# A change to a kernel

A Trainium2 kernel in Tile for eight cores. Each change is traced through the code before it is run; then its result is given, and at the end why.

## The inputs

From the reference program:

~~~python
kernel_name = 'mk_seq_preln_d1_jaxref_r8_bc7deb'
~~~

The reference program's inputs, by name, type and shape, before any split over the cores:

~~~text
L0_attn_x: bfloat16 [2, 2048, 256]
L0_attn_Wq: bfloat16 [256, 2048]
L0_attn_Wk: bfloat16 [256, 2048]
L0_attn_Wv: bfloat16 [256, 2048]
L0_attn_Wo: bfloat16 [2048, 256]
L0_attn_betas: bfloat16 [1, 16, 1, 128]
L0_ffn_gate_w: bfloat16 [32, 256]
L0_ffn_gate_bias: bfloat16 [32]
L0_ffn_w1: bfloat16 [32, 256, 128]
L0_ffn_w2: bfloat16 [32, 128, 256]
L0_ffn_w3: bfloat16 [32, 256, 128]
L0_ffn_shared_gate: bfloat16 [256, 256]
L0_ffn_shared_up: bfloat16 [256, 256]
L0_ffn_shared_down: bfloat16 [256, 256]
~~~

## The kernel

This version passes the check below.

~~~python
import numpy as np
import concourse.bass as bass
from concourse import mybir
BF = mybir.dt.bfloat16
F32 = mybir.dt.float32
U32 = mybir.dt.uint32
F16 = mybir.dt.float16
U16 = mybir.dt.uint16
AF = mybir.ActivationFunctionType
OP = mybir.AluOpType
AX = mybir.AxisListType
ALL8 = ("core_a", "core_b", "hbm")
GROUPS = [list(range(8))]
NEG = -1.0e30
QS = 2.0 ** -7
def input_shard_spec():
    return {
        "L0_attn_Wq": (None, ALL8),
        "L0_attn_Wk": (None, ALL8),
        "L0_attn_Wv": (None, ALL8),
        "L0_attn_betas": (None, ALL8, None, None),
        "L0_ffn_w1": (ALL8, None, None),
        "L0_ffn_w2": (ALL8, None, None),
        "L0_ffn_w3": (ALL8, None, None),
    }
def _np_bf16(a):
    import ml_dtypes
    return np.ascontiguousarray(np.asarray(a, dtype=np.float32)).astype(ml_dtypes.bfloat16)
def _consts():
    p = np.arange(128)
    half = p // 64
    cols = {}
    cols["ident"] = np.eye(128)
    s = p % 64
    t = np.arange(64)
    cols["cmask"] = np.where(t[None, :] <= s[:, None], 0.0, NEG)
    ind = np.zeros((128, 4, 9))
    for b in range(4):
        seg = 2 * b + half
        ind[:, b, :] = (seg[:, None] < np.arange(9)[None, :])
    cols["ind"] = ind.reshape(128, 36)
    cols["ones"] = np.ones((128, 128))
    sg = p // 8
    cols["llt"] = (sg[:, None] < sg[None, :]).astype(np.float32)
    cols["ls"] = ((sg[:, None] == sg[None, :]) & (p[:, None] < p[None, :])).astype(np.float32)
    cols["leq"] = (sg[:, None] == sg[None, :]).astype(np.float32)
    order, off, arrs = {}, 0, []
    for k, v in cols.items():
        order[k] = (off, v.shape[1])
        off += v.shape[1]
        arrs.append(v)
    cb = _np_bf16(np.concatenate(arrs, 1))
    f = {}
    f["iota"] = np.broadcast_to(np.arange(64), (128, 64))
    f["identf"] = np.eye(128)
    f["selm"] = np.stack([(p == 0) | (p == 2), p == 1, (p == 0) | (p == 1), p == 2], 1).astype(np.float32)
    f["rowbase"] = np.broadcast_to(2048.0 - 64.0 * np.arange(32), (128, 32))
    ford, off, arrs = {}, 0, []
    for k, v in f.items():
        ford[k] = (off, v.shape[1])
        off += v.shape[1]
        arrs.append(np.asarray(v, np.float32))
    cf = np.ascontiguousarray(np.concatenate(arrs, 1).astype(np.float32))
    return cb, order, cf, ford
def kernel(tc, ins, outs):
    nc = tc.nc
    V, A, G, T = nc.vector, nc.scalar, nc.gpsimd, nc.tensor
    x = ins["L0_attn_x"]
    out = outs[0]
    cb_np, cbo, cf_np, cfo = _consts()
    cb_d = nc.inline_tensor(cb_np, name="cst_bf")
    cf_d = nc.inline_tensor(cf_np, name="cst_f")
    pid = nc.partition_id()
    import contextlib
    es = contextlib.ExitStack()
    with es:
        P = es.enter_context(tc.tile_pool(name="persist", bufs=1))
        W = es.enter_context(tc.tile_pool(name="work", bufs=2))
        XP = es.enter_context(tc.tile_pool(name="xp", bufs=2))
        W1 = es.enter_context(tc.tile_pool(name="workp", bufs=1))
        PX = es.enter_context(tc.tile_pool(name="psx", bufs=1, space=bass.MemoryType.PSUM))
        P2 = es.enter_context(tc.tile_pool(name="ps2", bufs=2, space=bass.MemoryType.PSUM))
        def pp(shape, dt=F32):
            return P2.tile(shape, dt, name="pp", tag="pp")
        def pb(shape, dt=F32):
            return PX.tile(shape, dt, name="pb", tag="pb")
        def pq_r(shape, dt=F32):
            return PX.tile(shape, dt, name="pq", tag="pq")
        xown = [P.tile([128, 256], BF, name=f"xown{r}") for r in range(4)]
        xod = nc.dram_tensor("xod", [4, 128, 256], BF)
        def load_x(r):
            b, o = r // 2, (r % 2) * 1024
            nc.sync.dma_start(
                out=xod[r:r + 1, :, :].rearrange("a (s u) d -> s a u d", u=8),
                in_=x[b, o:o + 1024, :].rearrange("(s c u) d -> s c u d", c=8, u=8)[:, bass.ds(pid, 1), :, :],
            )
            nc.sync.dma_start(out=xown[r][:], in_=xod[r, :, :])
        xln = [P.tile([128, 256], BF, name=f"xln{r}") for r in range(4)]
        def load_xln(r):
            b, o = r // 2, (r % 2) * 1024
            nc.sync.dma_start(
                out=xln[r][:],
                in_=x[b, o:o + 1024, :].rearrange("(c p) d -> c p d", c=8)[bass.ds(pid, 1), :, :].rearrange("c p d -> (c p) d"),
            )
        load_xln(0)
        cb = P.tile([128, cb_np.shape[1]], BF, name="cb")
        nc.scalar.dma_start(out=cb[:], in_=cb_d[:, :])
        cf = P.tile([128, cf_np.shape[1]], F32, name="cf")
        nc.scalar.dma_start(out=cf[:], in_=cf_d[:, :])
        def C(k, a=None, b=None):
            o, n = cbo[k]
            return cb[:, o + (a or 0): o + (n if b is None else b)]
        def CF(k):
            o, n = cfo[k]
            return cf[:, o:o + n]
        def loadw(name, view, shape, eng):
            t = P.tile(shape, BF, name=name)
            eng.dma_start(out=t[:], in_=view)
            return t
        wq = loadw("wq", ins["L0_attn_Wq"][:, :].rearrange("(c p) f -> p c f", p=128), [128, 2, 256], nc.sync)
        wk = loadw("wk", ins["L0_attn_Wk"][:, :].rearrange("(c p) f -> p c f", p=128), [128, 2, 256], nc.scalar)
        wv = loadw("wv", ins["L0_attn_Wv"][:, :].rearrange("(c p) f -> p c f", p=128), [128, 2, 256], nc.sync)
        bet_in = P.tile([128, 256], BF, name="bet_in")
        nc.scalar.dma_start(out=bet_in[:], in_=ins["L0_attn_betas"].rearrange("a h b v -> (a b) (h v)").broadcast_to([128, 256]))
        for r in range(1, 4):
            load_xln(r)
        wo = loadw("wo", ins["L0_attn_Wo"][:, :].rearrange("(h p) f -> p h f", p=128), [128, 16, 256], nc.sync)
        w1 = loadw("w1", ins["L0_ffn_w1"].rearrange("e (c p) f -> p e c f", p=128), [128, 4, 2, 128], nc.sync)
        w3 = loadw("w3", ins["L0_ffn_w3"].rearrange("e (c p) f -> p e c f", p=128), [128, 4, 2, 128], nc.sync)
        w2 = loadw("w2", ins["L0_ffn_w2"].rearrange("e f d -> f e d"), [128, 4, 256], nc.sync)
        sg = loadw("sg", ins["L0_ffn_shared_gate"].rearrange("(c p) f -> p c f", p=128), [128, 2, 256], nc.sync)
        su = loadw("su", ins["L0_ffn_shared_up"].rearrange("(c p) f -> p c f", p=128), [128, 2, 256], nc.sync)
        sd = loadw("sd", ins["L0_ffn_shared_down"].rearrange("(c p) f -> p c f", p=128), [128, 2, 256], nc.sync)
        gwr = loadw("gwr", ins["L0_ffn_gate_w"][:, :], [32, 256], nc.sync)
        gbias = P.tile([128, 32], BF, name="gbias")
        nc.sync.dma_start(out=gbias[:], in_=ins["L0_ffn_gate_bias"].rearrange("(a e) -> a e", a=1).broadcast_to([128, 32]))
        ident = C("ident")
        ident16_ = P.tile([128, 128], F16, name="ident16")
        V.tensor_copy(ident16_[:], ident)
        ident16 = ident16_[:]
        nhalf = P.tile([128, 1], F32, name="nhalf")
        V.memset(nhalf[:], -0.5)
        def ln_stats(src, small):
            st = W.tile([128, 6], F32, name=small + "st")
            V.bn_stats(st[:], src)
            mv = W.tile([128, 2], F32, name=small + "mv")
            V.bn_aggr(mv[:], st[:])
            ve = W.tile([128, 1], F32, name=small + "ve")
            V.tensor_scalar(ve[:], mv[:, 1:2], 1e-5, None, OP.add)
            rs = W.tile([128, 1], F32, name=small + "rs")
            G.tensor_tensor(rs[:], ve[:], nhalf[:], OP.pow)
            return mv, rs
        identf = CF("identf")
        selm = CF("selm")
        PAY = 644
        xg_ = [XP.tile([128, 8, PAY], U16, name="xnT") for r in range(4)]
        for r in range(4):
            mine = W.tile([128, PAY], U16, name="mine", bufs=4)
            tp = pp([128, 2, 128], BF)
            for c in range(2):
                T.transpose(tp[:, c, :], xln[r][:, c * 128:(c + 1) * 128], ident)
            V.tensor_copy(mine[:, 0:256].bitcast(BF).rearrange("p (c t) -> p c t", c=2), tp[:])
            mv, rs = ln_stats(xln[r][:], "l1")
            bc = pp([128, 2, 128])
            T.matmul(bc[:, 1, :], mv[:, 0:1].broadcast_to([128, 128]), identf, start=True, stop=True, skip_group_check=True)
            T.matmul(bc[:, 0, :], rs[:].broadcast_to([128, 128]), identf, start=False, stop=True, skip_group_check=True)
            mh = W.tile([128, 128], F16, name="mh")
            V.tensor_scalar(mh[:], bc[:, 1, :], -1.0, None, OP.mult)
            ml = W.tile([128, 128], F32, name="ml")
            V.tensor_tensor(ml[:], bc[:, 1, :], mh[:], OP.add)
            V.tensor_scalar(ml[:], ml[:], selm[:, 1:2], -1.0, OP.mult, OP.mult)
            V.scalar_tensor_tensor(mine[:, 512:640].bitcast(F16), mh[:], selm[:, 0:1], ml[:], OP.mult, OP.add)
            A.copy(mine[:, 256:512].bitcast(F32), bc[:, 0, :])
            A.copy(mine[:, 640:642].bitcast(F32), rs[:])
            V.memset(mine[:, 642:644], 0)
            with tc.collective(replica_groups=GROUPS, shared_outs=[xg_[r][:]], sems=1, stream="ln") as cc:
                inc = cc.remote_dma_broadcast_einops(xg_[r][:], mine[:], remote_sem=cc.sems[0], repeat="R p f -> S p R f")
                cc.wait_inc(cc.sems[0], inc, acquire=[xg_[r][:]])
        wqs = P.tile([128, 2, 256], BF, name="wqs")
        V.tensor_scalar(wqs[:], wq[:], QS, None, OP.mult)
        cst = {}
        for nm, w in (("k", wk), ("q", wqs), ("v", wv)):
            cs = pp([128, 256])
            for c in range(2):
                T.matmul(cs[:], C("ones"), w[:, c, :], start=(c == 0), stop=(c == 1))
            ch_ = W.tile([128, 256], F16, name="csh")
            A.copy(ch_[:], cs[:])
            cl = W.tile([128, 256], F32, name="csl")
            V.tensor_tensor(cl[:], cs[:], ch_[:], OP.subtract)
            V.tensor_scalar(cl[:], cl[:], selm[:, 3:4], None, OP.mult)
            t = P.tile([128, 256], F16, name="cst" + nm)
            V.scalar_tensor_tensor(t[:], ch_[:], selm[:, 2:3], cl[:], OP.mult, OP.add)
            cst[nm] = t
        for r in range(4):
            load_x(r)
        iotaf = P.tile([128, 64, 16], BF, name="iotaf")
        G.tensor_copy(iotaf[:], CF("iota").unsqueeze(2).broadcast_to([128, 64, 16]))
        ones16 = P.tile([128, 2], F16, name="ones16")
        V.memset(ones16[:], 1.0)
        beta = P.tile([128, 256], F32, name="beta")
        beta1 = P.tile([128, 256], F32, name="beta1")
        bt = W.tile([128, 256], F32, name="bt")
        A.activation(bt[:], bet_in[:], AF.Tanh, scale=0.5)
        V.tensor_scalar(beta[:], bt[:], 0.5, 0.5, OP.mult, OP.add)
        V.tensor_scalar(beta1[:], bt[:], -0.5, 0.5, OP.mult, OP.add)
        NP = 2
        Az = [P.tile([128, 2, 128], BF, name=f"az{i}") for i in range(3)]
        Bz = [P.tile([128, 2, 128], F16, name=f"bz{i}") for i in range(3)]
        Pd = [P.tile([128, 8, 128], F16, name=f"pd{i}") for i in range(NP)]
        for t in Bz + Pd:
            G.memset(t[:], 0.0)
        for t in Az:
            V.tensor_copy(t[:], ident.unsqueeze(1).broadcast_to([128, 2, 128]))
        mst = PX.tile([128, 2, 2, 128], F32, name="mst")
        zero = W.tile([128, 512], BF, name="e", bufs=3)
        G.memset(zero[:], 0.0)
        T.matmul(mst[:].rearrange("p a b c -> p (a b c)"), zero[:, 0:128], zero[:], start=True, stop=False, skip_group_check=True)
        qbias = P.tile([128, 1], F32, name="qbias")
        V.memset(qbias[:], float(np.log(QS)))
        gwT = P.tile([128, 2, 32], F32, name="gwT")
        tpg = pp([128, 2, 32], BF)
        for c in range(2):
            T.transpose(tpg[:, c, :], gwr[:, c * 128:(c + 1) * 128], ident[0:32, 0:32])
        V.tensor_copy(gwT[:], tpg[:])
        onesf = W.tile([128, 128], F32, name="xn")
        V.memset(onesf[:], 1.0)
        cg_ = pp([128, 32])
        for c in range(2):
            T.matmul(cg_[:], onesf[:], gwT[:, c, :], start=(c == 0), stop=(c == 1))
        cgw = P.tile([128, 32], F32, name="cgw")
        V.tensor_copy(cgw[:], cg_[:])
        scale = float(128 ** -0.5)
        cmask8 = C("cmask").unsqueeze(1).broadcast_to([128, 8, 64])
        ds = [dict() for _ in range(8)]
        zcar = {}
        Mbf = {}
        snds = {}
        def prepA(ch, d):
            r, hf = ch // 2, ch % 2
            xr = xg_[r]
            hs4 = slice(hf * 4, hf * 4 + 4)
            mov = lambda c: xr[:, hs4, c * 128:(c + 1) * 128].bitcast(BF)
            movm = xr[:, hs4, 512:640].bitcast(F16)
            rbc = xr[:, hs4, 256:512].bitcast(F32)
            raw = W.tile([128, 2, 2, 512], F32, name="raw")
            sig = W.tile([128, 2, 2, 512], BF, name="sig", bufs=3)
            def project(kq, w, cs):
                for h in range(2):
                    hs = slice(h * 128, (h + 1) * 128)
                    pq = pp([128, 4, 128])
                    for c in range(2):
                        T.matmul(pq[:], w[:, c, hs], mov(c), start=(c == 0), stop=False)
                    T.matmul(pq[:], cs[:, hs], movm, start=False, stop=True)
                    rw_ = raw[:, kq, h, :]
                    V.tensor_tensor(rw_.rearrange("p (a b) -> p a b", a=4), pq[:], rbc, OP.mult)
                    e = W.tile([128, 512], BF, name="e", bufs=3)
                    if kq == 0:
                        A.activation(e[:], rw_, AF.Exp)
                        V.tensor_scalar(e[:], e[:], 1.0, None, OP.min)
                        V.scalar_tensor_tensor(sig[:, kq, h, :], rw_, 0.0, e[:], OP.max, OP.add)
                    else:
                        rl = W.tile([128, 512], BF, name="rl")
                        A.activation(e[:], rw_, AF.Exp, bias=qbias[:], scale=1.0 / QS)
                        A.activation(rl[:], rw_, AF.Relu)
                        V.tensor_scalar(e[:], e[:], QS, None, OP.min)
                        G.tensor_tensor(sig[:, kq, h, :], rl[:], e[:], OP.add)
            project(0, wk, cst["k"])
            yield
            project(1, wqs, cst["q"])
            d["sig"] = sig
            yield
            v32 = W.tile([128, 4, 256], F32, name="v32", bufs=1)
            for j in range(4):
                R = hf * 4 + j
                pv = pp([128, 256])
                for c in range(2):
                    T.matmul(pv[:], xr[:, R, c * 128:(c + 1) * 128].bitcast(BF), wv[:, c, :], start=(c == 0), stop=False)
                T.matmul(pv[:], xr[:, R, 512:640].bitcast(F16), cst["v"][:], start=False, stop=True)
                A.activation(v32[:, j], pv[:], AF.Copy, scale=xr[:, R, 640:642].bitcast(F32))
            vb = W.tile([128, 4, 2, 128], F16, name="vb", bufs=3)
            vd32 = W.tile([128, 4, 256], F32, name="vd32", bufs=1)
            vdh = W.tile([128, 4, 256], F16, name="vdh")
            vdl = W.tile([128, 4, 256], F16, name="vdl")
            bc4 = lambda t: t[:].unsqueeze(1).broadcast_to([128, 2, 256])
            for g in range(2):
                js = slice(2 * g, 2 * g + 2)
                G.tensor_tensor(vd32[:, js], v32[:, js], bc4(beta1), OP.mult)
                G.tensor_copy(vdh[:, js], vd32[:, js])
                G.tensor_tensor(vdl[:, js], vd32[:, js], vdh[:, js], OP.subtract)
                G.tensor_tensor(vb[:, js].rearrange("p j h v -> p j (h v)"), v32[:, js], bc4(beta), OP.mult)
            d["vb"] = vb
            d["raw"], d["vdh"], d["vdl"] = raw, vdh, vdl
            yield
        def prepB(ch, d):
            b = ch // 4
            raw, sig, vdh, vdl = d["raw"], d["sig"], d["vdh"], d["vdl"]
            S = pb([128, 8, 64])
            T.matmul(S[:], ident, cmask8, start=True, stop=False, skip_group_check=True)
            for j in range(4):
                for h in range(2):
                    for sgm in range(2):
                        t0 = j * 128 + sgm * 64
                        T.matmul(S[sgm * 64:(sgm + 1) * 64, j * 2 + h, :], raw[:, 1, h, t0:t0 + 64], raw[:, 0, h, t0:t0 + 64],
                                 start=False, stop=True, skip_group_check=True)
            mx = W.tile([128, 8], F32, name="mx")
            V.tensor_reduce(mx[:], S[:], AX.X, OP.max)
            D = W.tile([128, 8, 64], F32, name="D")
            V.tensor_tensor(D[:], S[:], mx[:].unsqueeze(2).broadcast_to([128, 8, 64]), OP.subtract)
            pd = Pd[ch % NP]
            for g in range(2):
                sl = slice(g * 64, (g + 1) * 64)
                A.activation(pd[sl, :, sl], D[sl], AF.Exp, scale=scale / QS)
            yield
            skn = W.tile([128, 4, 2, 128], BF, name="skn")
            tp = pb([128, 4, 2, 128], BF)
            for j in range(4):
                for h in range(2):
                    T.transpose(tp[:, j, h, :], sig[:, 0, h, j * 128:(j + 1) * 128], ident)
            A.copy(skn[:], tp[:])
            d["skn"] = skn
            zp = pb([128, 2, 9])
            first = True
            for h in range(2):
                for j in range(4):
                    T.matmul(zp[:, h, :], skn[:, j, h, :], C("ind", 9 * j, 9 * j + 9), start=first, stop=(j == 3), skip_group_check=True)
                    first = False
            zf = W.tile([128, 2, 9], F32, name="zf")
            if ch % 4 == 0:
                V.tensor_scalar(zf[:], zp[:], 1.0 / 128, None, OP.add)
            else:
                V.tensor_tensor(zf[:], zp[:], zcar[b][:, :, 8:9].broadcast_to([128, 2, 9]), OP.add)
            zcar[b] = zf
            zb = W.tile([128, 2, 2, 9], BF, name="zb")
            V.tensor_scalar(zb[:, 0], zf[:], -1.0, None, OP.mult)
            V.tensor_copy(zb[:, 1], zf[:])
            dns = pb([128, 32])
            dn = dns[:, 0:32].rearrange("p (j a b s) -> p j a b s", j=4, a=2, b=2)
            first = True
            for j in range(4):
                for kq in range(2):
                    for h in range(2):
                        T.matmul(dn[:, j, kq, h, :], sig[:, kq, h, j * 128:(j + 1) * 128], zb[:, kq, h, 2 * j:2 * j + 2],
                                 start=first, stop=True, skip_group_check=True)
                        first = False
            rden = W.tile([128, 4, 2, 2], F32, name="rden", bufs=3)
            for g in range(2):
                sl = slice(g * 64, (g + 1) * 64)
                V.reciprocal(rden[sl].rearrange("p j a b -> p (j a b)"), dn[sl].rearrange("p j a b s -> p (j a b) s")[:, :, g])
            d["rden"] = rden
            yield
            ptp = pb([128, 8, 128], F16)
            for i in range(8):
                T.transpose(ptp[:, i, :], pd[:, i, :], ident16)
            pt = W.tile([128, 8, 128], F16, name="pt")
            A.copy(pt[:], ptp[:])
            dns = pb([128, 16])
            for i in range(8):
                T.matmul(dns[:, 2 * i:2 * i + 2], pt[:, i, :], ones16[:], start=(i == 0), stop=True, skip_group_check=True)
            rsm = W.tile([128, 8], F32, name="rsm")
            V.reciprocal(rsm[:], dns[:, 0:16:2])
            yield
            ad = W.tile([128, 4, 2, 128], F32, name="ad", bufs=3)
            for g in range(2):
                pv = pb([128, 2, 2, 128])
                for jj in range(2):
                    for h in range(2):
                        j = 2 * g + jj
                        T.matmul(pv[:, jj, h, :], pt[:, j * 2 + h, :], vdh[:, j, h * 128:(h + 1) * 128], start=(jj == 0 and h == 0), stop=False, skip_group_check=True)
                        T.matmul(pv[:, jj, h, :], pt[:, j * 2 + h, :], vdl[:, j, h * 128:(h + 1) * 128], start=False, stop=True, skip_group_check=True)
                for i in range(4):
                    A.activation(ad[:, 2 * g + i // 2, i % 2, :], pv[:, i // 2, i % 2, :], AF.Copy, scale=rsm[:, 4 * g + i:4 * g + i + 1])
            d["ad"] = ad
            yield
        st_ = {}
        def stage1(n):
            ch, j = n // 4, n % 4
            d = ds[ch]
            sig, skn, rden = d["sig"], d["skn"], d["rden"]
            tk = slice(j * 128, (j + 1) * 128)
            c1 = PX.tile([128, 512], F32, name="c1")
            gb = c1[:, 0:256].rearrange("p (h a t) -> p h a t", h=2, a=2)
            sp = c1[:, 256:512].rearrange("p (h t) -> p h t", h=2)
            first = True
            for h in range(2):
                T.matmul(gb[:, h, 0, :], sig[:, 0, h, tk], sig[:, 0, h, j * 128:j * 128 + 64], start=first, stop=True, skip_group_check=True)
                first = False
                T.matmul(gb[:, h, 1, :], sig[:, 0, h, tk], sig[:, 1, h, j * 128 + 64:j * 128 + 128], start=False, stop=True, skip_group_check=True)
            az, bz = Az[n % 3], Bz[n % 3]
            V.tensor_tensor(az[64:128, :, 0:64], gb[64:128, :, 0, :], rden[64:128, j, 0, :].unsqueeze(2).broadcast_to([64, 2, 64]), OP.mult)
            A.copy(bz[0:64, :, 64:128], gb[0:64, :, 1, :])
            St = W.tile([128, 2, 128], BF, name="St", bufs=3)
            for h in range(2):
                T.matmul(sp[:, h, :], az[:, h, :], skn[:, j, h, :], start=False, stop=True, skip_group_check=True)
            A.copy(St[:], sp)
            st_[n] = dict(St=St, bz=bz)
        def stage2(n):
            ch, j = n // 4, n % 4
            b, blk = n // 16, n % 16
            d, t = ds[ch], st_[n]
            sig, vb, rden = d["sig"], d["vb"], d["rden"]
            tk = slice(j * 128, (j + 1) * 128)
            E = W.tile([128, 2, 128], F16, name="E", bufs=3)
            xa = P2.tile([128, 2, 2, 128], F32, name="xa", tag="xa")
            X, am = xa[:, 0], xa[:, 1]
            mb = W.tile([128, 2, 128], BF, name="mb") if blk < 15 else None
            if blk == 0:
                V.tensor_copy(E[:], vb[:, j])
            else:
                for h in range(2):
                    T.matmul(X[:, h, :], sig[:, 0, h, tk], Mbf[b][:, h, :], start=(h == 0), stop=True, skip_group_check=True)
            for h in range(2):
                if blk > 0:
                    V.scalar_tensor_tensor(E[:, h, :], X[:, h, :], rden[:, j, 0, h:h + 1], vb[:, j, h, :], OP.mult, OP.add)
                if blk < 15:
                    T.matmul(mst[:, b, h, :], t["St"][:, h, :], E[:, h, :], start=False, stop=True, skip_group_check=True)
                    A.copy(mb[:, h, :], mst[:, b, h, :])
            if blk > 0:
                for h in range(2):
                    T.matmul(am[:, h, :], sig[:, 1, h, tk], Mbf[b][:, h, :], start=False, stop=False, skip_group_check=True)
            for h in range(2):
                T.matmul(am[:, h, :], t["bz"][:, h, :], E[:, h, :], start=(blk == 0 and h == 0), stop=True, skip_group_check=True)
            if blk < 15:
                Mbf[b] = mb
            t["X"], t["am"] = X, am
        def stage3(n):
            ch, j = n // 4, n % 4
            r, hf = ch // 2, ch % 2
            d, t = ds[ch], st_.pop(n)
            X, am, ad, rden = t["X"], t["am"], d["ad"], d["rden"]
            if n % 8 == 0:
                snds[r] = W.tile([128, 2, 16, 2, 64], F16, name="snd")
            snd = snds[r]
            at = W.tile([128, 2, 128], F32, name="at", bufs=3)
            for h in range(2):
                V.scalar_tensor_tensor(at[:, h, :], am[:, h, :], rden[:, j, 1, h:h + 1], ad[:, j, h, :], OP.mult, OP.add)
            for h in range(2):
                T.transpose(X[:, h, :], at[:, h, :], identf)
            sb = hf * 8 + 2 * j
            aTv = X.rearrange("p h (s t) -> p s h t", s=2)
            A.copy(snd[:, 0, sb:sb + 2, :, :], aTv)
            V.tensor_tensor(snd[:, 1, sb:sb + 2, :, :], aTv, snd[:, 0, sb:sb + 2, :, :], OP.subtract)
        RT = P.tile([128, 32], F32, name="RT")
        RTb = P.tile([128, 32], BF, name="RTb")
        tables = [nc.dram_tensor(f"obtab{r}", [2048, 256], BF) for r in range(4)]
        outd = [nc.dram_tensor(f"outd{r}", [1024, 256], BF) for r in range(4)]
        def send_out(r, acc):
            od = outd[r]
            with tc.collective(replica_groups=GROUPS, shared_outs=[od[:, :]], sems=1, stream="out") as cc:
                inc = cc.remote_dma_broadcast_einops(od[:, :], acc[:], remote_sem=cc.sems[0], repeat="R (s u) f -> S (s R u) f", sizes={"u": 8})
                cc.wait_inc(cc.sems[0], inc, acquire=[od[:, :]])
            b, o = r // 2, (r % 2) * 1024
            nc.sync.dma_start(out=out[b, o:o + 1024, :], in_=od[:, :])
        def post(r):
            pq_ = pq_r if r < 3 else pp
            po = pq_([128, 256])
            sv = [snds[r][:, u].rearrange("p a h t -> p (a h t)") for u in range(2)]
            for i in range(16):
                for u in range(2):
                    T.matmul(po[:], sv[u][:, i::16], wo[:, i, :], start=(i == 0 and u == 0), stop=(i == 15 and u == 1))
                if i == 7:
                    yield
            x2 = W1.tile([128, 256], F32, name="x2")
            V.tensor_tensor(x2[:], po[:], xown[r][:], OP.add)
            tp = pq_([128, 2, 128])
            for c in range(2):
                T.transpose(tp[:, c, :], x2[:, c * 128:(c + 1) * 128], identf)
            xTf = W1.tile([128, 2, 128], F32, name="x2Tf")
            A.copy(xTf[:], tp[:])
            mv, rs = ln_stats(x2[:], "l2")
            nm = W1.tile([128, 2], F32, name="nm")
            V.tensor_scalar(nm[:, 0:1], mv[:, 0:1], -1.0, None, OP.mult)
            V.tensor_scalar(nm[:, 1:2], rs[:], 0.5, None, OP.mult)
            pay = W1.tile([128, 288], BF, name="pay")
            lg = pq_([128, 32])
            for c in range(2):
                T.matmul(lg[:], xTf[:, c, :], gwT[:, c, :], start=(c == 0), stop=(c == 1))
            lgm = W1.tile([128, 32], F32, name="lgm")
            V.scalar_tensor_tensor(lgm[:], cgw[:], nm[:, 0:1], lg[:], OP.mult, OP.add)
            th = W1.tile([128, 32], F32, name="gth")
            A.activation(th[:], lgm[:], AF.Tanh, scale=nm[:, 1:2])
            V.tensor_scalar(pay[:, 0:256], x2[:], mv[:, 0:1], rs[:], OP.subtract, OP.mult)
            scr = W1.tile([128, 32], F32, name="scr")
            V.tensor_scalar(scr[:], th[:], 0.5, 0.5, OP.mult, OP.add)
            sc = W1.tile([128, 32], F32, name="sc")
            V.tensor_tensor(sc[:], scr[:], gbias[:], OP.add)
            g8 = W1.tile([128, 4, 8], F32, name="g8")
            for g in range(4):
                V.max(g8[:, g, :], sc[:, g * 8:(g + 1) * 8])
            gs = W1.tile([128, 8], F32, name="gs")
            V.memset(gs[:], NEG)
            V.tensor_tensor(gs[:, 0:4], g8[:, :, 0], g8[:, :, 1], OP.add)
            m8 = W1.tile([128, 8], F32, name="m8")
            V.max(m8[:], gs[:])
            gm = W1.tile([128, 4], F32, name="gm")
            V.tensor_scalar(gm[:], gs[:, 0:4], m8[:, 1:2], None, OP.is_ge)
            tmp = W1.tile([128, 4, 8], F32, name="tmp")
            V.tensor_tensor(tmp[:], sc[:].rearrange("p (g e) -> p g e", g=4), gm[:].unsqueeze(2).broadcast_to([128, 4, 8]), OP.mult)
            tmpf = tmp[:].rearrange("p g e -> p (g e)")
            t8 = W1.tile([128, 8], F32, name="t8")
            V.max(t8[:], tmpf)
            V.memset(t8[:, 4:8], 3.0e38)
            tr = W1.tile([128, 32], F32, name="tr")
            V.match_replace(tr[:], t8[:], tmpf, -3.0e38)
            mk = pay[:, 256:288]
            V.tensor_scalar(mk, tr[:], -2.0e38, None, OP.is_lt)
            wt = W1.tile([128, 32], F32, name="wt")
            V.tensor_tensor(wt[:], scr[:], mk, OP.mult)
            ws = W1.tile([128, 1], F32, name="ws")
            V.tensor_reduce(ws[:], wt[:], AX.X, OP.add)
            V.tensor_scalar(ws[:], ws[:], 1e-20, None, OP.add)
            V.reciprocal(ws[:], ws[:])
            V.tensor_scalar(wt[:], wt[:], ws[:], None, OP.mult)
            al = W1.tile([128, 8, 288], BF, name="al")
            with tc.collective(replica_groups=GROUPS, shared_outs=[al[:]], sems=1, stream="x2") as cc:
                inc = cc.remote_dma_broadcast_einops(al[:], pay[:], remote_sem=cc.sems[0], repeat="R p f -> S p R f")
                cc.wait_inc(cc.sems[0], inc, acquire=[al[:]])
            yield
            tpb = pq_([128, 2, 128], BF)
            for c in range(2):
                T.transpose(tpb[:, c, :], pay[:, c * 128:(c + 1) * 128], ident)
            xT = W1.tile([128, 2, 128], BF, name="x2T")
            A.copy(xT[:], tpb[:])
            hgu = pq_([128, 2, 2, 128])
            hg, hu = hgu[:, 0], hgu[:, 1]
            for (dst, w) in ((hg, sg), (hu, su)):
                for fc in range(2):
                    for c in range(2):
                        T.matmul(dst[:, fc, :], w[:, c, fc * 128:(fc + 1) * 128], xT[:, c, :],
                                 start=(dst is hg and fc == 0 and c == 0), stop=(c == 1), skip_group_check=True)
            sth = W1.tile([128, 256], F32, name="sth")
            A.activation(sth[:], hg.rearrange("p a b -> p (a b)"), AF.Tanh, scale=0.5)
            sl_ = W1.tile([128, 256], F32, name="sl")
            V.scalar_tensor_tensor(sl_[:], sth[:], 1.0, hg.rearrange("p a b -> p (a b)"), OP.add, OP.mult)
            hs = W1.tile([128, 2, 128], BF, name="hs")
            V.scalar_tensor_tensor(hs[:].rearrange("p a b -> p (a b)"), sl_[:], 0.5, hu.rearrange("p a b -> p (a b)"), OP.mult, OP.mult)
            pd_ = pq_([128, 256])
            for fc in range(2):
                T.matmul(pd_[:], hs[:, fc, :], sd[:, fc, :], start=(fc == 0), stop=(fc == 1))
            base = W1.tile([128, 256], F32, name="base", bufs=2)
            V.tensor_tensor(base[:], pd_[:], x2[:], OP.add)
            yield
            m = al[:, :, 256:288]
            Tt = W1.tile([128, 32], F32, name="Tt")
            V.tensor_reduce(Tt[:], m.rearrange("p r e -> p e r"), AX.X, OP.add)
            Tb = W1.tile([128, 32], BF, name="Tb")
            V.tensor_copy(Tb[:], Tt[:])
            pos = pq_([128, 8, 32])
            T.matmul(pos[:], C("llt"), Tb[:].unsqueeze(1).broadcast_to([128, 8, 32]), start=True, stop=False, skip_group_check=True)
            if r > 0:
                T.matmul(pos[:], C("ones"), RTb[:].unsqueeze(1).broadcast_to([128, 8, 32]), start=False, stop=False, skip_group_check=True)
            T.matmul(pos[:], C("ls"), m, start=False, stop=False, skip_group_check=True)
            for s in range(1, 8):
                T.matmul(pos[:, s:8, :], C("leq"), m[:, 0:8 - s, :], start=False, stop=(s == 7), skip_group_check=True)
            if r == 0:
                V.tensor_copy(RT[:], Tt[:])
            else:
                V.tensor_tensor(RT[:], RT[:], Tt[:], OP.add)
            V.tensor_copy(RTb[:], RT[:])
            pm = W1.tile([128, 8, 32], F32, name="pm")
            V.scalar_tensor_tensor(pm[:].rearrange("p a b -> p (a b)"), m.rearrange("p a b -> p a b"), -4096.0, pos[:], OP.mult, OP.add) if False else \
                V.scalar_tensor_tensor(pm[:], m, -4096.0, pos[:], OP.mult, OP.add)
            p4 = W1.tile([128, 8, 4], BF, name="p4")
            V.tensor_scalar(p4[:], pm[:, :, bass.ds(pid * 4, 4)], 4096.0, None, OP.add)
            oh = W1.tile([128, 2, 64, 16], BF, name="oh")
            for g in range(2):
                V.tensor_tensor(oh[:, g], p4[:, 4 * g:4 * g + 4].rearrange("p a b -> p (a b)").unsqueeze(1).broadcast_to([128, 64, 16]), iotaf[:], OP.is_equal)
            xg = pq_([128, 2, 4, 64])
            for R in range(8):
                for c in range(2):
                    T.matmul(xg[:, c], al[:, R, c * 128:(c + 1) * 128], oh[:, R // 4, :, (R % 4) * 4:(R % 4) * 4 + 4].rearrange("p s e -> p e s"),
                             start=(R == 0 and c == 0), stop=(R == 7), skip_group_check=True)
            xgs = W1.tile([128, 2, 256], BF, name="xgs")
            A.copy(xgs[:], xg[:].rearrange("p c e s -> p c (e s)"))
            yield
            h13 = pq_([128, 2, 256])
            h1, h3 = h13[:, 0], h13[:, 1]
            for (dst, w) in ((h1, w1), (h3, w3)):
                for e in range(4):
                    for c in range(2):
                        T.matmul(dst[:, e * 64:(e + 1) * 64], w[:, e, c, :], xgs[:, c, e * 64:(e + 1) * 64],
                                 start=(dst is h1 and e == 0 and c == 0), stop=(c == 1), skip_group_check=True)
            eth = W1.tile([128, 256], F32, name="sth")
            A.activation(eth[:], h1, AF.Tanh, scale=0.5)
            esl = W1.tile([128, 256], F32, name="sl")
            V.scalar_tensor_tensor(esl[:], eth[:], 1.0, h1, OP.add, OP.mult)
            hT = W1.tile([128, 256], BF, name="hT")
            V.tensor_tensor(hT[:], esl[:], h3, OP.mult)
            ob = pq_([128, 2, 256])
            for e in range(4):
                T.matmul(ob[(e % 2) * 64:(e % 2) * 64 + 64, e // 2, :], hT[:, e * 64:(e + 1) * 64], w2[:, e, :], start=(e < 2), stop=True, skip_group_check=True)
            obs = W1.tile([128, 2, 256], BF, name="obs")
            A.copy(obs[:], ob[:])
            tab = tables[r]
            with tc.collective(replica_groups=GROUPS, shared_outs=[tab[:, :]], sems=1, stream="ob") as cc:
                inc = cc.remote_dma_broadcast_einops(tab[:, :], obs[:], remote_sem=cc.sems[0], repeat="R p t f -> S (R t p) f")
                cc.wait_inc(cc.sems[0], inc, acquire=[tab[:, :]])
            yield
            pmo = W1.tile([128, 32], F32, name="pmo")
            V.tensor_copy(pmo[:], pm[:, bass.ds(pid, 1), :].rearrange("p a e -> p (a e)"))
            kp = W1.tile([128, 32], F32, name="kp")
            V.tensor_scalar(kp[:], pmo[:], -4032.0, None, OP.is_lt)
            rw = W1.tile([128, 32], F32, name="rw")
            V.scalar_tensor_tensor(rw[:], pmo[:], -1.0, CF("rowbase"), OP.mult, OP.add)
            V.tensor_scalar(rw[:], rw[:], -4096.0, None, OP.add)
            V.tensor_tensor(rw[:], rw[:], kp[:], OP.mult)
            r8 = W1.tile([128, 8], F32, name="r8")
            V.max(r8[:], rw[:])
            ri = W1.tile([128, 4], U32, name="ri", bufs=2)
            V.tensor_scalar(ri[:], r8[:, 0:4], -1.0, 2048.0, OP.mult, OP.add)
            wk4 = W1.tile([128, 4], F32, name="wk4", bufs=2)
            for k in range(4):
                wj = W1.tile([128, 32], F32, name="wj")
                V.scalar_tensor_tensor(wj[:], rw[:], r8[:, k:k + 1], wt[:], OP.is_equal, OP.mult, accum_out=wk4[:, k:k + 1])
            fins[r] = (tab, ri, wk4, base)
        fins = {}
        def fin(r):
            tab, ri, wk4, base = fins[r]
            gs_ = []
            for k in range(4):
                g = W1.tile([128, 256], BF, name=f"gat{k}")
                G.memset(g[:], 0.0)
                G.indirect_dma_start(out=g[:], out_offset=None, in_=tab[:, :], in_offset=bass.IndirectOffsetOnAxis(ap=ri[:, k:k + 1], axis=0),
                                     bounds_check=2047, oob_is_err=False)
                gs_.append(g)
            yield
            acc = base
            for k in range(4):
                nx = W1.tile([128, 256], F32 if k < 3 else BF, name=f"acc{k}")
                V.scalar_tensor_tensor(nx[:], gs_[k][:], wk4[:, k:k + 1], acc[:], OP.mult, OP.add)
                acc = nx
            send_out(r, acc)
            yield
        def drain(g):
            for _ in g:
                pass
        drain(prepA(0, ds[0]))
        drain(prepB(0, ds[0]))
        drain(prepA(1, ds[1]))
        stage1(0)
        pg, bg, ag, fg = iter(()), iter(()), iter(()), iter(())
        steps = {0: 2, 1: 1, 3: 1, 4: 1, 5: 1}
        for n in range(33):
            ch, j = n // 4, n % 4
            if n < 32 and j == 0:
                drain(bg)
                drain(ag)
                bg = prepB(ch + 1, ds[ch + 1]) if ch < 7 else iter(())
                ag = prepA(ch + 2, ds[ch + 2]) if ch < 6 else iter(())
            if j == 3:
                drain(bg)
            if n < 32:
                stage2(n)
            if n + 1 < 32:
                stage1(n + 1)
            if n > 0:
                stage3(n - 1)
                if n % 8 == 0:
                    pg = post(n // 8 - 1)
            for _ in range(steps.get(n % 8, 0)):
                next(pg, None)
            if n % 8 == 2 and n > 16:
                fg = fin(n // 8 - 2)
                next(fg)
            if n % 8 == 6:
                next(fg, None)
            next(bg, None)
            next(ag, None)
        next(pg, None)
        f2 = fin(2)
        next(f2)
        for _ in range(3):
            next(pg, None)
        drain(f2)
        drain(pg)
        drain(fin(3))
~~~

## The check

Each version is built for the chip and then run in the instruction-level simulator with its race detector on. The run must end, and the outputs must be finite and agree with the reference within bounds. A version can fail by a data race, a semaphore race, a deadlock, NaN or inf, wrong values, a read of memory that it has not written, or a refusal by the build. The simulator fills memory that was never written with NaN and refuses most reads of bytes that still belong to an earlier tile. Tile gives a tile its slot at its first write; tiles of one tag take their slots in the order in which the code first writes them, while other ready work may be reordered; a deadlock over slots is found when the kernel is built. The race detector takes semaphore waits and drains, with what follows from them, as order. Queue order serves between TensorE's matmuls and transposes, except in the row-tile case below; on another engine it does not order a compute instruction's write after an earlier compute instruction's read, whatever the distance. It also counts as data races, when nothing orders them, two engines on one PSUM bank and 32-partition quadrant, reads included; two matmuls from different row tiles of one tiling mode into one bank and quadrant; and two Pool instructions in which different Q7 cores both read or both write the same 16 partitions, the cores being counted from each operand's start partition. A wait on an engine's compute instruction covers its earlier compute instructions. Most reads of SBUF or PSUM bytes last written under another tensor's name are refused, padding included.

## Change 1, to the kernel above

~~~diff
--- before.py
+++ after.py
@@ -195,20 +195,13 @@
             load_x(r)
         iotaf = P.tile([128, 64, 16], BF, name="iotaf")
         G.tensor_copy(iotaf[:], CF("iota").unsqueeze(2).broadcast_to([128, 64, 16]))
-        ones16 = P.tile([128, 2], F16, name="ones16")
-        V.memset(ones16[:], 1.0)
         beta = P.tile([128, 256], F32, name="beta")
         beta1 = P.tile([128, 256], F32, name="beta1")
         bt = W.tile([128, 256], F32, name="bt")
         A.activation(bt[:], bet_in[:], AF.Tanh, scale=0.5)
         V.tensor_scalar(beta[:], bt[:], 0.5, 0.5, OP.mult, OP.add)
         V.tensor_scalar(beta1[:], bt[:], -0.5, 0.5, OP.mult, OP.add)
-        NP = 2
         Az = [P.tile([128, 2, 128], BF, name=f"az{i}") for i in range(3)]
-        Bz = [P.tile([128, 2, 128], F16, name=f"bz{i}") for i in range(3)]
-        Pd = [P.tile([128, 8, 128], F16, name=f"pd{i}") for i in range(NP)]
-        for t in Bz + Pd:
-            G.memset(t[:], 0.0)
         for t in Az:
             V.tensor_copy(t[:], ident.unsqueeze(1).broadcast_to([128, 2, 128]))
         mst = PX.tile([128, 2, 2, 128], F32, name="mst")
@@ -279,13 +272,13 @@
                 A.activation(v32[:, j], pv[:], AF.Copy, scale=xr[:, R, 640:642].bitcast(F32))
             vb = W.tile([128, 4, 2, 128], F16, name="vb", bufs=3)
             vd32 = W.tile([128, 4, 256], F32, name="vd32", bufs=1)
-            vdh = W.tile([128, 4, 256], F16, name="vdh")
-            vdl = W.tile([128, 4, 256], F16, name="vdl")
+            vdh = W.tile([128, 4, 256], F16, name="vdh", bufs=3)
+            vdl = W.tile([128, 4, 256], F16, name="vdl", bufs=3)
             bc4 = lambda t: t[:].unsqueeze(1).broadcast_to([128, 2, 256])
             for g in range(2):
                 js = slice(2 * g, 2 * g + 2)
                 G.tensor_tensor(vd32[:, js], v32[:, js], bc4(beta1), OP.mult)
-                G.tensor_copy(vdh[:, js], vd32[:, js])
+                A.copy(vdh[:, js], vd32[:, js])
                 G.tensor_tensor(vdl[:, js], vd32[:, js], vdh[:, js], OP.subtract)
                 G.tensor_tensor(vb[:, js].rearrange("p j h v -> p j (h v)"), v32[:, js], bc4(beta), OP.mult)
             d["vb"] = vb
@@ -302,14 +295,16 @@
                         t0 = j * 128 + sgm * 64
                         T.matmul(S[sgm * 64:(sgm + 1) * 64, j * 2 + h, :], raw[:, 1, h, t0:t0 + 64], raw[:, 0, h, t0:t0 + 64],
                                  start=False, stop=True, skip_group_check=True)
-            mx = W.tile([128, 8], F32, name="mx")
-            V.tensor_reduce(mx[:], S[:], AX.X, OP.max)
-            D = W.tile([128, 8, 64], F32, name="D")
-            V.tensor_tensor(D[:], S[:], mx[:].unsqueeze(2).broadcast_to([128, 8, 64]), OP.subtract)
-            pd = Pd[ch % NP]
-            for g in range(2):
-                sl = slice(g * 64, (g + 1) * 64)
-                A.activation(pd[sl, :, sl], D[sl], AF.Exp, scale=scale / QS)
+            nmx = W.tile([128, 8], F32, name="nmx")
+            V.tensor_reduce(nmx[:], S[:], AX.X, OP.max)
+            V.tensor_scalar(nmx[:], nmx[:], -scale / QS, None, OP.mult)
+            pf = W.tile([128, 8, 64], F32, name="pf")
+            rsm = W.tile([128, 8], F32, name="rsm")
+            for i in range(8):
+                A.activation(pf[:, i, :], S[:, i, :], AF.Exp, bias=nmx[:, i:i + 1], scale=scale / QS, accum_out=rsm[:, i:i + 1])
+            V.reciprocal(rsm[:], rsm[:])
+            pe = W.tile([128, 8, 64], F16, name="pe")
+            G.tensor_tensor(pe[:], pf[:], rsm[:].unsqueeze(2).broadcast_to([128, 8, 64]), OP.mult)
             yield
             skn = W.tile([128, 4, 2, 128], BF, name="skn")
             tp = pb([128, 4, 2, 128], BF)
@@ -333,49 +328,43 @@
             zb = W.tile([128, 2, 2, 9], BF, name="zb")
             V.tensor_scalar(zb[:, 0], zf[:], -1.0, None, OP.mult)
             V.tensor_copy(zb[:, 1], zf[:])
-            dns = pb([128, 32])
-            dn = dns[:, 0:32].rearrange("p (j a b s) -> p j a b s", j=4, a=2, b=2)
+            dn = pb([128, 4, 2, 2])
             first = True
             for j in range(4):
-                for kq in range(2):
-                    for h in range(2):
-                        T.matmul(dn[:, j, kq, h, :], sig[:, kq, h, j * 128:(j + 1) * 128], zb[:, kq, h, 2 * j:2 * j + 2],
-                                 start=first, stop=True, skip_group_check=True)
-                        first = False
-            rden = W.tile([128, 4, 2, 2], F32, name="rden", bufs=3)
+                for h in range(2):
+                    T.matmul(dn[:, j, h, :], sig[:, 0, h, j * 128:(j + 1) * 128], zb[:, 0, h, 2 * j:2 * j + 2],
+                             start=first, stop=True, skip_group_check=True)
+                    first = False
+            rden = W.tile([128, 4, 2], F32, name="rden", bufs=3)
             for g in range(2):
                 sl = slice(g * 64, (g + 1) * 64)
-                V.reciprocal(rden[sl].rearrange("p j a b -> p (j a b)"), dn[sl].rearrange("p j a b s -> p (j a b) s")[:, :, g])
+                V.reciprocal(rden[sl].rearrange("p j a -> p (j a)"), dn[sl].rearrange("p j a s -> p (j a) s")[:, :, g])
+            sqn = W.tile([128, 2, 512], BF, name="sqn")
+            for h in range(2):
+                dq = pb([128, 512])
+                for c in range(8):
+                    T.matmul(dq[:, c * 64:(c + 1) * 64], zb[:, 1, h, c:c + 1].broadcast_to([128, 128]), sig[:, 1, h, c * 64:(c + 1) * 64],
+                             start=(c == 0), stop=True, skip_group_check=True)
+                rq = W.tile([128, 512], F32, name="rq")
+                V.reciprocal(rq[:], dq[:])
+                G.tensor_tensor(sqn[:, h, :], sig[:, 1, h, :], rq[:], OP.mult)
+            d["sqn"] = sqn
             d["rden"] = rden
             yield
-            ptp = pb([128, 8, 128], F16)
+            ptp = pb([128, 8, 64], F16)
             for i in range(8):
-                T.transpose(ptp[:, i, :], pd[:, i, :], ident16)
-            pt = W.tile([128, 8, 128], F16, name="pt")
+                for g in range(2):
+                    sl = slice(g * 64, (g + 1) * 64)
+                    T.transpose(ptp[sl, i, :], pe[sl, i, :], ident16[sl, sl])
+            pt = W.tile([128, 8, 64], F16, name="pt", bufs=3)
             A.copy(pt[:], ptp[:])
-            dns = pb([128, 16])
-            for i in range(8):
-                T.matmul(dns[:, 2 * i:2 * i + 2], pt[:, i, :], ones16[:], start=(i == 0), stop=True, skip_group_check=True)
-            rsm = W.tile([128, 8], F32, name="rsm")
-            V.reciprocal(rsm[:], dns[:, 0:16:2])
-            yield
-            ad = W.tile([128, 4, 2, 128], F32, name="ad", bufs=3)
-            for g in range(2):
-                pv = pb([128, 2, 2, 128])
-                for jj in range(2):
-                    for h in range(2):
-                        j = 2 * g + jj
-                        T.matmul(pv[:, jj, h, :], pt[:, j * 2 + h, :], vdh[:, j, h * 128:(h + 1) * 128], start=(jj == 0 and h == 0), stop=False, skip_group_check=True)
-                        T.matmul(pv[:, jj, h, :], pt[:, j * 2 + h, :], vdl[:, j, h * 128:(h + 1) * 128], start=False, stop=True, skip_group_check=True)
-                for i in range(4):
-                    A.activation(ad[:, 2 * g + i // 2, i % 2, :], pv[:, i // 2, i % 2, :], AF.Copy, scale=rsm[:, 4 * g + i:4 * g + i + 1])
-            d["ad"] = ad
+            d["pt"] = pt
             yield
         st_ = {}
         def stage1(n):
             ch, j = n // 4, n % 4
             d = ds[ch]
-            sig, skn, rden = d["sig"], d["skn"], d["rden"]
+            sig, skn, rden, sqn = d["sig"], d["skn"], d["rden"], d["sqn"]
             tk = slice(j * 128, (j + 1) * 128)
             c1 = PX.tile([128, 512], F32, name="c1")
             gb = c1[:, 0:256].rearrange("p (h a t) -> p h a t", h=2, a=2)
@@ -384,10 +373,11 @@
             for h in range(2):
                 T.matmul(gb[:, h, 0, :], sig[:, 0, h, tk], sig[:, 0, h, j * 128:j * 128 + 64], start=first, stop=True, skip_group_check=True)
                 first = False
-                T.matmul(gb[:, h, 1, :], sig[:, 0, h, tk], sig[:, 1, h, j * 128 + 64:j * 128 + 128], start=False, stop=True, skip_group_check=True)
-            az, bz = Az[n % 3], Bz[n % 3]
-            V.tensor_tensor(az[64:128, :, 0:64], gb[64:128, :, 0, :], rden[64:128, j, 0, :].unsqueeze(2).broadcast_to([64, 2, 64]), OP.mult)
-            A.copy(bz[0:64, :, 64:128], gb[0:64, :, 1, :])
+                T.matmul(gb[:, h, 1, :], sig[:, 0, h, tk], sqn[:, h, j * 128 + 64:j * 128 + 128], start=False, stop=True, skip_group_check=True)
+            az = Az[n % 3]
+            bz = W.tile([64, 2, 64], F16, name="bz", bufs=3)
+            V.tensor_tensor(az[64:128, :, 0:64], gb[64:128, :, 0, :], rden[64:128, j, :].unsqueeze(2).broadcast_to([64, 2, 64]), OP.mult)
+            A.copy(bz[:], gb[0:64, :, 1, :])
             St = W.tile([128, 2, 128], BF, name="St", bufs=3)
             for h in range(2):
                 T.matmul(sp[:, h, :], az[:, h, :], skn[:, j, h, :], start=False, stop=True, skip_group_check=True)
@@ -397,7 +387,7 @@
             ch, j = n // 4, n % 4
             b, blk = n // 16, n % 16
             d, t = ds[ch], st_[n]
-            sig, vb, rden = d["sig"], d["vb"], d["rden"]
+            sig, vb, rden, sqn, pt = d["sig"], d["vb"], d["rden"], d["sqn"], d["pt"]
             tk = slice(j * 128, (j + 1) * 128)
             E = W.tile([128, 2, 128], F16, name="E", bufs=3)
             xa = P2.tile([128, 2, 2, 128], F32, name="xa", tag="xa")
@@ -408,17 +398,24 @@
             else:
                 for h in range(2):
                     T.matmul(X[:, h, :], sig[:, 0, h, tk], Mbf[b][:, h, :], start=(h == 0), stop=True, skip_group_check=True)
+            first = blk == 0
+            for h in range(2):
+                for sgm in range(2):
+                    sl = slice(sgm * 64, (sgm + 1) * 64)
+                    for u in (d["vdh"], d["vdl"]):
+                        T.matmul(am[:, h, sl], u[sl, j, h * 128:(h + 1) * 128], pt[sl, j * 2 + h, :], start=first, stop=False, skip_group_check=True)
+                        first = False
             for h in range(2):
                 if blk > 0:
-                    V.scalar_tensor_tensor(E[:, h, :], X[:, h, :], rden[:, j, 0, h:h + 1], vb[:, j, h, :], OP.mult, OP.add)
+                    V.scalar_tensor_tensor(E[:, h, :], X[:, h, :], rden[:, j, h:h + 1], vb[:, j, h, :], OP.mult, OP.add)
                 if blk < 15:
                     T.matmul(mst[:, b, h, :], t["St"][:, h, :], E[:, h, :], start=False, stop=True, skip_group_check=True)
                     A.copy(mb[:, h, :], mst[:, b, h, :])
             if blk > 0:
                 for h in range(2):
-                    T.matmul(am[:, h, :], sig[:, 1, h, tk], Mbf[b][:, h, :], start=False, stop=False, skip_group_check=True)
+                    T.matmul(am[:, h, :], Mbf[b][:, h, :], sqn[:, h, tk], start=False, stop=False, skip_group_check=True)
             for h in range(2):
-                T.matmul(am[:, h, :], t["bz"][:, h, :], E[:, h, :], start=(blk == 0 and h == 0), stop=True, skip_group_check=True)
+                T.matmul(am[:, h, 64:128], E[0:64, h, :], t["bz"][:, h, :], start=False, stop=True, skip_group_check=True)
             if blk < 15:
                 Mbf[b] = mb
             t["X"], t["am"] = X, am
@@ -426,17 +423,12 @@
             ch, j = n // 4, n % 4
             r, hf = ch // 2, ch % 2
             d, t = ds[ch], st_.pop(n)
-            X, am, ad, rden = t["X"], t["am"], d["ad"], d["rden"]
+            am = t["am"]
             if n % 8 == 0:
                 snds[r] = W.tile([128, 2, 16, 2, 64], F16, name="snd")
             snd = snds[r]
-            at = W.tile([128, 2, 128], F32, name="at", bufs=3)
-            for h in range(2):
-                V.scalar_tensor_tensor(at[:, h, :], am[:, h, :], rden[:, j, 1, h:h + 1], ad[:, j, h, :], OP.mult, OP.add)
-            for h in range(2):
-                T.transpose(X[:, h, :], at[:, h, :], identf)
             sb = hf * 8 + 2 * j
-            aTv = X.rearrange("p h (s t) -> p s h t", s=2)
+            aTv = am.rearrange("p h (s t) -> p s h t", s=2)
             A.copy(snd[:, 0, sb:sb + 2, :, :], aTv)
             V.tensor_tensor(snd[:, 1, sb:sb + 2, :, :], aTv, snd[:, 0, sb:sb + 2, :, :], OP.subtract)
         RT = P.tile([128, 32], F32, name="RT")
~~~

### Trace

1. The hunks, in order.
 - Setup: `ones16`, `NP`, `Bz`, `Pd` and their memsets go.
 - prepA: `vdh`, `vdl` get bufs=3; `vdh` is written by `A.copy` instead of `G.tensor_copy`.
 - prepB softmax: `mx`, `D`, `pd` become `nmx`, `pf`, `rsm`, `pe` (all 128 partitions, 64 columns); the row sum comes from `accum_out`.
 - prepB denominators: `dn` covers only kq=0, `rden` shrinks to [128,4,2], and new `dq` (tag pb), `rq` and `sqn` normalise the queries.
 - prepB transposes: `ptp` becomes [128,8,64], made of 64x64 transposes; `pt` is bufs=3; `ad` goes.
 - stage1: the query operand is `sqn`; `bz` is a [64,2,64] work tile.
 - stage2: `am` becomes [v, t]; new matmuls on `vdh`/`vdl` with `pt` at `sl`; the state and `bz` matmuls swap operands.
 - stage3: `at` and its transposes go; `snd` reads `am`.

2. Setup. Do removed names still have readers? `ones16` was read only by the removed row-sum matmuls, `Pd` by the old softmax, `Bz` by the old stage1. `ident16` and `identf` remain. The zeros of `Bz` served columns and rows that the new `bz` does not name: it holds tokens 0-63 against queries 64-127, and is wholly written by `A.copy(bz[:], gb[0:64, :, 1, :])`.

3. prepA. `A.copy(vdh[:, js], vd32[:, js])` is an SBUF read and write on ScalarE, legal there. Its input comes from the Pool product and its output feeds the Pool subtract, both through tiles that Tile tracks. Lifetime: at ch=0, prepA(2) writes a third `vdh` while chunks 0 and 1 are live, so three slots are needed and given. prepA(3) starts at n=4, after stage2(3) is written. No slot cycle there.

4. Softmax. With `scale/QS` = 0.0884*128 = 11.3, the masked score of about -1e30 becomes about -1.1e31 in fp32, finite, and exp gives 0. Each row's maximum gives exp(0)=1, so `rsm` is at least about 1 and its reciprocal is finite. All eight columns of `rsm` are written by `accum_out` before `V.reciprocal`. `pe` is written whole by the Pool multiply. Pool's operands all start at partition 0, so each core keeps to its own 16 partitions. Values and writers hold.

5. Denominators. `zb[:, 1, h, c:c + 1].broadcast_to([128, 128])` as stationary gives every output partition the sum over features of z times q. For c=0 it serves tokens 0-63, for c=7 tokens 448-511; the old code took column 2j+g for segment 2j+g, the same index. `dq` is 512 fp32, exactly one bank, and start only at c=0 clears it; later columns find clear bits and overwrite. `sqn` for h=0 and h=1 covers all 1024 columns. bufs=2 suffices: prepB(2) begins at n=4, after stage2(3), the last reader of chunk 0's `sqn`.

6. Transposes. `T.transpose(ptp[sl, i, :], pe[sl, i, :], ident16[sl, sl])` uses row tile 0 writing partitions 0-63, then row tile 64 writing partitions 64-127. Is that two row tiles in one bank and quadrant? The bank is shared (8*64*2 = 1024 bytes), but quadrants 0-1 and 2-3 are disjoint, so the bank-and-quadrant condition is not met. Every byte of `ptp` is written before `A.copy(pt[:], ptp[:])`.

7. stage2, shapes. For `u[sl, j, h * 128:(h + 1) * 128]` the stationary is 64 by 128, `pt[sl, j * 2 + h, :]` is 64 by 64, and the output `am[:, h, sl]` is 128 partitions by 64 columns. The contraction is over the segment's keys, output [v, t]; the math matches the removed `pv`. `sqn[:, h, tk]` against `Mbf` also yields [v, t]. Flags: at blk=0 the first matmul has start=True and clears the bank; at blk>0 `X` at h=0 has cleared it, since `xa` is 2*2*128*4 = 2048 bytes, one bank. Accumulation is sound.

8. stage2, array rows. Which part of the array does each new matmul use? At n=0, h=0:
 - sgm=0, `vdh`: rows 0-63, output partitions 0-127, columns 0-63 of `am`.
 - sgm=0, `vdl`: the same.
 - sgm=1, `vdh`: rows 64-127, output partitions 0-127, columns 64-127 of the same bank.
 - sgm=1, `vdl`: the same.
 Then h=1 returns to rows 0-63, and so on. The K=64, M=128 shape is one tiling mode with row tiles at 0 and 64. Both write all four quadrants of the one `xa` bank, in adjacent instructions.

9. Does anything order sgm=0 before sgm=1? The columns are disjoint, so no data dependence exists between those two. Both are TensorE instructions of one queue, and the check says queue order serves "except in the row-tile case below". The Trainium skill's PSUM page says different row tiles may not access one bank at the same time, that software must synchronise them, and that such a pair into one bank and quadrant was measured to raise the collision error. In this code no instruction of another engine stands between the `u` loop's two segments: `vdh`, `vdl` and `pt` are already complete operands, and Tile adds only queue order for a same-bank TensorE pair. Neither another tile nor another quadrant separates them, unlike step 6. The conflict stands at n=0 and repeats at n=16 and n=31, twice per head pass.

10. Does the passing code's S block share this? There `raw[:, 1, h, ...]` contracts over all 128 rows and only the output partitions split, so those are column tiles in different quadrants. It gives no cover to step 8.

11. Remaining places. `T.matmul(am[:, h, 64:128], E[0:64, h, :], ...)` also uses row tile 0 in that bank; at blk=0 `E` is a VectorE copy of `vb` that need not wait for the sgm=1 matmuls, so it adds a further pair. stage3's `A.copy` and `V.tensor_tensor` both read `am`'s bank, but the second reads `snd[:, 0]` that the first writes, so they are ordered. SBUF: `ad` (12 KiB), `at` (3 KiB) and `Pd` (4 KiB) go, against about 8 KiB for `sqn` and `rq` and 4 KiB for the extra `vdh`/`vdl` slots; growth is not a concern.

12. Weighing: values, initial writes, slots and operand legality held in steps 2 to 7. The one fault is the row-tile pair of step 8, present on every schedule because the matmuls carry no ordering wait between them. The forecast is that the race detector reports two TensorE writes from different row tiles into the `xa` bank.

Verdict before the run: it fails with a data race (chance of passing: 4 in 100).

### Result

The version failed with a data race.

~~~text
concourse.bass_interp.WorkerRaceCondition: Worker process crashed during simulation: 1 (exit code 1), 2 (exit code 1), 3 (exit code 1), 4 (exit code 1), 5 (exit code 1), 6 (exit code 1), 7 (exit code 1), 8 (exit code 1)
Worker 1 raised bass_rust.PsumBankConflict: PSUM bank conflict (core 0): PE WRITE(xa_638) and the earlier PE WRITE(xa_638) both use PSUM bank 6, partitions 0-31, and nothing orders them: the earlier instruction is PE instruction #304 and engine PE is only synchronized with PE instructions through #294. PSUM collision: two Tensor Engine matmuls from different row tiles (stationary operands at SBUF partitions 0 and 64, tiling mode 64x128) write the same PSUM bank quadrant (partitions 0-127 and 0-127) without ordering. The PE array runs different row tiles of one tiling mode concurrently; on trn2 [cut]
Prior Instruction I-642 :  PE Matmult out=[dt.float32@xa_638_set+256:[[512, 128], [1, 64]]] in=[dt.float16@pt_548_set:[[512, 64], [1, 64]], dt.float16@vdl_426_set:[[1024, 64], [1, 128]]] start_tensor_calc=False stop_tensor_calc=False tile_size=(64, 128) tile_position=(0, 0) ldweights=False  layer=timed_kernel
Current Instruction I-643 :  PE Matmult out=[dt.float32@xa_638_set+320:[[512, 128], [1, 64]]] in=[dt.float16@pt_548_set+32768:[[512, 64], [1, 64]], dt.float16@vdh_425_set+65536:[[1024, 64], [1, 128]]] start_tensor_calc=False stop_tensor_calc=False tile_size=(64, 128) tile_position=(64, 0) ldweights=False  layer=timed_kernel
Prior Instruction Traceback:
File "kernel.py", line 644, in kernel
stage2(n)
File "kernel.py", line 406, in stage2
T.matmul(am[:, h, sl], u[sl, j, h * 128:(h + 1) * 128], pt[sl, j * 2 + h, :], start=first, stop=False, skip_group_check=True)
~~~

## Trying a fix

Step 8 found this: `vdl_426` at `tile_position=(0, 0)` writes `xa_638` at +256, then `vdh_425` at (64, 0) writes +320, the same bank 6. Contracting over all 128 rows against a zero-padded, block-diagonal `pt` leaves one row tile; the eight PSUM banks are already taken.

~~~diff
--- before.py
+++ after.py
@@ -203,4 +203,7 @@
         V.tensor_scalar(beta1[:], bt[:], -0.5, 0.5, OP.mult, OP.add)
         Az = [P.tile([128, 2, 128], BF, name=f"az{i}") for i in range(3)]
+        Pt = [P.tile([128, 8, 128], F16, name=f"ptz{i}") for i in range(3)]
+        for t in Pt:
+            G.memset(t[:], 0.0)
         for t in Az:
             V.tensor_copy(t[:], ident.unsqueeze(1).broadcast_to([128, 2, 128]))
@@ -357,6 +360,8 @@
                     sl = slice(g * 64, (g + 1) * 64)
                     T.transpose(ptp[sl, i, :], pe[sl, i, :], ident16[sl, sl])
-            pt = W.tile([128, 8, 64], F16, name="pt", bufs=3)
-            A.copy(pt[:], ptp[:])
+            pt = Pt[ch % 3]
+            for g in range(2):
+                sl = slice(g * 64, (g + 1) * 64)
+                A.copy(pt[sl, :, sl], ptp[sl])
             d["pt"] = pt
             yield
@@ -401,9 +406,7 @@
             first = blk == 0
             for h in range(2):
-                for sgm in range(2):
-                    sl = slice(sgm * 64, (sgm + 1) * 64)
-                    for u in (d["vdh"], d["vdl"]):
-                        T.matmul(am[:, h, sl], u[sl, j, h * 128:(h + 1) * 128], pt[sl, j * 2 + h, :], start=first, stop=False, skip_group_check=True)
-                        first = False
+                for u in (d["vdh"], d["vdl"]):
+                    T.matmul(am[:, h, :], u[:, j, h * 128:(h + 1) * 128], pt[:, j * 2 + h, :], start=first, stop=False, skip_group_check=True)
+                    first = False
             for h in range(2):
                 if blk > 0:
~~~

The `vdh` and `vdl` matmuls now use the whole array, and the only 64-row matmul left in the `xa` bank is `E[0:64]`, always at row tile 0. The off-diagonal zeros persist because only diagonal blocks are rewritten. The new tiles take 6 KiB instead of 3 KiB, below what the change freed. The remaining risk is a second fault in later stages or the bf16 rounding of `sqn`, neither reached by the failing run. Chance of passing: 86 in 100.

The patched version passed the check.

The pass confirms that whole-array contractions remove the race, and that the later stages and the bf16 `sqn` stay within bounds; it was not run on a chip. The patch cures the fault without adding a wait between the matmuls. It gives up the compact `pt` and the 64-row contractions over `vdh` and `vdl`. In the forecast, "neither reached" holds for the effect of `sqn` on the outputs; in the code, `sqn` of chunk 0 is written before the reported matmul.

## Why change 1 failed

Different row tiles of one tiling mode may not write one PSUM bank and quadrant unordered; queue order does not serve. The check, the message and the Trainium skill's PSUM page state it. Before the change, the zero-padded `Pd` kept these contractions at 128 rows. A chip would be harmed too: the skill page measured error 1004 for such pairs at 4 or more fp32 columns, and these write 64.

The trace in hindsight. Step 8 decided it, with step 9 finding no ordering. Step 9 is false in "twice per head pass": each head has one change from row tile 0 to 64, and one change back lies between heads, three in all per `stage2` call. The loop runs in every call, so the values of `n` named there are only examples. Step 2 names the wrong readers: the old softmax wrote `Pd`, which the transposes of `prepB` read, and the old `stage1` wrote `Bz`, which `stage2` read as `t["bz"]`. All of those readers went with the change, so its conclusion holds.

Step 11's "adds a further pair" is a guess that no run tested: a `mst` matmul over all 128 rows, reading the same `E`, is written between. The patched version keeps the `E[0:64, h, :]` matmul but has no partner at partition 64 in that bank.

The patched version also keeps the 64x64 transposes of step 6 and passes, so the simulator accepts them. The softmax and `sqn` code of steps 4 and 5 and the `vdh`/`vdl` slots of step 3 are unchanged in it.

To carry over. When a matmul's contraction is split over operand slices starting at different SBUF partitions, check whether the resulting row tiles write one PSUM bank and quadrant with only queue order between them; disjoint columns do not help.
